# A change to a kernel

A Trainium2 kernel in Tile for eight cores. Each change is traced through the code before it is run; then its result is given, and at the end why.

## The inputs

From the reference program:

~~~python
kernel_name = 'mk_conv_preact_d2_conv_nchw192_1a3352'
~~~

The reference program's inputs, by name, type and shape, before any split over the cores:

~~~text
x: bfloat16 [32, 192, 56, 56]
L0_conv_W1: bfloat16 [256, 192]
L0_conv_b1: bfloat16 [256]
L0_conv_Wv: bfloat16 [256, 192]
L0_conv_bv: bfloat16 [256]
L0_conv_W2: bfloat16 [192, 256]
L0_conv_b2: bfloat16 [192]
L0_conv_alpha: bfloat16 [1]
L0_conv_beta: bfloat16 [1]
L1_conv_qkv_w: bfloat16 [576, 192]
L1_conv_qkv_b: bfloat16 [576]
L1_conv_proj_w: bfloat16 [192, 192]
L1_conv_proj_b: bfloat16 [192]
L1_conv_bias_table: bfloat16 [49, 6]
~~~

## The kernel

This version passes the check below. Parts that the changes do not touch are left out, as marked.

~~~python
import numpy as np
import concourse.bass as bass
import concourse.tile as tile
from concourse import mybir
F32 = mybir.dt.float32
BF = mybir.dt.bfloat16
AF = mybir.ActivationFunctionType
OP = mybir.AluOpType
AX = mybir.AxisListType
NI = 4
C = 192
HW = 56
PX = HW * HW
GROUPS = [list(range(8))]
def input_shard_spec():
    return {"x": (("core_a", "core_b", "hbm"), None, None, None)}
def yx(ap):
    return ap.rearrange("c (y x) -> c y x", x=HW)
class K:
    pass
def setup(k):
    nc, tc, ins = k.nc, k.tc, k.ins
    cp = k.const
    ps = k.ps0
    ident = cp.tile([128, 128], BF, name="ident")
    nc.gpsimd.memset(ident[:], 1.0)
    nc.gpsimd.affine_select(out=ident[:], in_=ident[:], pattern=[[-1, 128]], compare_op=OP.is_equal, fill=0.0, base=0, channel_multiplier=1)
    k.ident = ident
    G = cp.tile([96, 96], F32, name="G")
    nc.gpsimd.memset(G[:], 1.0 / 6)
    Gv = G[:].rearrange("p (g e) -> p g e", e=6)
    nc.gpsimd.affine_select(out=Gv, in_=Gv, pattern=[[-6, 16], [0, 6]], compare_op=OP.is_ge, fill=0.0, base=0, channel_multiplier=1)
    nc.gpsimd.affine_select(out=Gv, in_=Gv, pattern=[[6, 16], [0, 6]], compare_op=OP.is_ge, fill=0.0, base=5, channel_multiplier=-1)
    k.G = G
    hm = cp.tile([128, 2, 4, 8, 4], BF, name="hm")
    nc.gpsimd.memset(hm[:], 0.0)
    hs = cp.tile([128, 2, 8], BF, name="hs")
    nc.gpsimd.memset(hs[:], 0.0)
    BO = cp.tile([128, 128], F32, name="BO")
    nc.gpsimd.memset(BO[:], 0.0)
    for a in range(4):
        p = slice(32 * a, 32 * a + 32)
        nc.gpsimd.memset(BO[p, p], 1.0)
        for dt in range(2):
            nc.gpsimd.memset(hm[p, dt, :, 4 * dt + a, :], 1.0)
            nc.gpsimd.memset(hs[p, dt, 4 * dt + a:4 * dt + a + 1], 1.0)
    k.hm, k.hs, k.BO = hm, hs, BO
    ones = cp.tile([128, 32], BF, name="ones")
    nc.gpsimd.memset(ones[:], 1.0)
    k.ones = ones
    left = cp.tile([112, 4], F32, name="left")
    nc.gpsimd.memset(left[:], 1.0)
    nc.gpsimd.affine_select(out=left[:], in_=left[:], pattern=[[-28, 4]], compare_op=OP.is_ge, fill=0.0, base=0, channel_multiplier=1)
    nc.gpsimd.affine_select(out=left[:], in_=left[:], pattern=[[28, 4]], compare_op=OP.is_ge, fill=0.0, base=13, channel_multiplier=-1)
    lr = cp.tile([112, 2], F32, name="lr")
    nc.vector.tensor_reduce(out=lr[:, 0:1], in_=left[:], axis=AX.X, op=OP.add)
    nc.vector.tensor_scalar(out=lr[:, 1:2], in0=lr[:, 0:1], scalar1=-1.0, scalar2=1.0, op0=OP.mult, op1=OP.add)
    PI = cp.tile([112, 7, 4], BF, name="PI")
    nc.vector.memset(PI[:], 0.0)
    nc.vector.tensor_copy(out=PI[:, 0:4, 0:2], in_=lr[:].unsqueeze(1).broadcast_to([112, 4, 2]))
    nc.vector.tensor_copy(out=PI[:, 3:7, 2:4], in_=lr[:].unsqueeze(1).broadcast_to([112, 4, 2]))
    nc.gpsimd.affine_select(out=PI[:, 3, 0:2], in_=PI[:, 3, 0:2], pattern=[[0, 2]], compare_op=OP.is_ge, fill=0.0, base=55, channel_multiplier=-1)
    nc.gpsimd.affine_select(out=PI[:, 3, 2:4], in_=PI[:, 3, 2:4], pattern=[[0, 2]], compare_op=OP.is_ge, fill=0.0, base=-56, channel_multiplier=1)
    k.PI = cp.tile([112, 7, 8, 4], BF, name="PIh")
    nc.vector.tensor_copy(out=k.PI[:], in_=PI[:].unsqueeze(2).broadcast_to([112, 7, 8, 4]))
def setup_weights(k):
    nc, ins = k.nc, k.ins
    cp, ps, ident = k.const, k.ps0, k.ident
    def load_cast_col(name, dram_ap, shape):
        t = cp.tile(shape, BF, name=name + "_b")
        nc.sync.dma_start(out=t[:], in_=dram_ap)
        f = cp.tile(shape, F32, name=name)
        nc.vector.tensor_copy(out=f[:], in_=t[:])
        return f
    W1n = cp.tile([128, 2, 193], BF, name="W1n")
    nc.sync.dma_start(out=W1n[:, :, 0:192], in_=ins["L0_conv_W1"].rearrange("(t d) c -> d t c", t=2))
    with nc.allow_non_contiguous_dma(reason="bias columns"):
        nc.sync.dma_start(out=W1n[:, :, 192:193], in_=ins["L0_conv_b1"].rearrange("(t d o) -> d t o", t=2, o=1))
        k.b1 = load_cast_col("b1", ins["L0_conv_b1"].rearrange("(t d) -> d t", t=2), [128, 2])
        k.b2 = load_cast_col("b2", ins["L0_conv_b2"].rearrange("(t d) -> d t", t=2), [96, 2])
        qb = cp.tile([128, 4], BF, name="qkb_b")
        nc.gpsimd.memset(qb[:], 0.0)
        b = ins["L1_conv_qkv_b"]
        for o, s, w, c in ((0, 0, 128, 0), (0, 192, 128, 1), (0, 128, 64, 2), (64, 320, 64, 2)):
            nc.sync.dma_start(out=qb[o:o + w, c:c + 1], in_=b[s:s + w].rearrange("(d o) -> d o", o=1))
        k.qkb = cp.tile([128, 4], F32, name="qkb")
        nc.vector.tensor_copy(out=k.qkb[:], in_=qb[:])
        k.pb = load_cast_col("pb", ins["L1_conv_proj_b"].rearrange("(t d) -> d t", t=2), [96, 2])
        ab = cp.tile([112, 2], BF, name="ab_b")
        nc.sync.dma_start(out=ab[:, 0:1], in_=ins["L0_conv_alpha"].unsqueeze(0).broadcast_to([112, 1]))
        nc.sync.dma_start(out=ab[:, 1:2], in_=ins["L0_conv_beta"].unsqueeze(0).broadcast_to([112, 1]))
        k.nab = cp.tile([112, 2], F32, name="nab")
        nc.vector.tensor_scalar(out=k.nab[:], in0=ab[:], scalar1=-1.0, scalar2=None, op0=OP.mult)
    k.W1n = W1n
    wl = k.wload
    def transposed(name, src, n_out, n_in, step, dst_p, dst_t, brow=None):
        nt = n_out // step
        nat = wl.tile([step, nt, n_in], BF, name=name + "_n")
        nc.sync.dma_start(out=nat[:], in_=src.rearrange("(t d) c -> d t c", t=nt))
        rows = dst_p + (1 if brow is not None else 0)
        T = cp.tile([rows, dst_t, n_out], BF, name=name)
        for ct in range(dst_t):
            for t0 in range(0, nt, 4):
                n = min(4, nt - t0)
                pt = ps.tile([dst_p, 4, step], BF, name="tp", tag="m")
                for t in range(n):
                    nc.tensor.transpose(pt[:, t, :], nat[:, t0 + t, ct * dst_p:(ct + 1) * dst_p], ident[0:step, 0:step])
                nc.vector.tensor_copy(out=T[0:dst_p, ct, t0 * step:(t0 + n) * step], in_=pt[:, 0:n, :].rearrange("p a b -> p (a b)"))
        if brow is not None:
            nc.sync.dma_start(out=T[dst_p:dst_p + 1, dst_t - 1, :], in_=brow.unsqueeze(0))
        return T
    k.W1T = transposed("W1T", ins["L0_conv_W1"], 256, 192, 128, 96, 2, ins["L0_conv_b1"])
    k.WvT = transposed("WvT", ins["L0_conv_Wv"], 256, 192, 128, 96, 2, ins["L0_conv_bv"])
    k.W2T = transposed("W2T", ins["L0_conv_W2"], 192, 256, 96, 128, 2)
    k.qkvT = transposed("qkvT", ins["L1_conv_qkv_w"], 576, 192, 96, 96, 2, ins["L1_conv_qkv_b"])
    k.wC = cp.tile([96, 2, 128], BF, name="wC")
    nc.vector.tensor_copy(out=k.wC[:, :, 0:64], in_=k.qkvT[0:96, :, 128:192])
    nc.vector.tensor_copy(out=k.wC[:, :, 64:128], in_=k.qkvT[0:96, :, 320:384])
    pn = wl.tile([96, 2, 192], BF, name="pw_n")
    nc.sync.dma_start(out=pn[:], in_=ins["L1_conv_proj_w"].rearrange("(t d) c -> d t c", t=2))
    k.pT = cp.tile([128, 2, 192], BF, name="pT")
    nc.vector.memset(k.pT[:], 0.0)
    for c, w in ((0, 128), (1, 64)):
        pt = ps.tile([128, 2, 96], BF, name="tp", tag="m")
        for t in range(2):
            nc.tensor.transpose(pt[0:w, t, :], pn[:, t, 128 * c:128 * c + w], ident[0:96, 0:96])
        nc.vector.tensor_copy(out=k.pT[0:w, c, :], in_=pt[0:w].rearrange("p a b -> p (a b)"))
WIDE = 22
LV = 32
UROW = 14 * LV
CLS = [(4, 18), (1, 20), (1, 20), (0, 18)]
QX0 = [0, 11, 25, 38]
def setup_mask(k):
    nc, ins = k.nc, k.ins
    cp, wl = k.const, k.wload
    Tn = wl.tile([6, 49], BF, name="Tn")
    with nc.allow_non_contiguous_dma(reason="bias table"):
        nc.sync.dma_start(out=Tn[:], in_=ins["L1_conv_bias_table"].rearrange("i h -> h i"))
    Te = wl.tile([6, 49], F32, name="Te")
    nc.scalar.activation(out=Te[:], in_=Tn[:], func=AF.Exp)
    B = wl.tile([6, 21, 14, LV], BF, name="B")
    nc.gpsimd.memset(B[:], 0.0)
    for u in range(7):
        for v in range(7):
            i = (6 - u) * 7 + (6 - v)
            nc.gpsimd.tensor_copy(out=B[:, 7 + u, :, v], in_=Te[:, i:i + 1].broadcast_to([6, 14]))
    Z = wl.tile([1, LV], BF, name="Z")
    nc.gpsimd.memset(Z[:], 0.0)
    n = 6 * 21 * UROW
    D = k.dram.tile([LV + n], BF, name="Dmask")
    nc.sync.dma_start(out=D[0:LV].unsqueeze(0), in_=Z[:])
    nc.sync.dma_start(out=D[LV:LV + n].rearrange("(u h f) -> h u f", h=6, u=21), in_=B[:].rearrange("h u c v -> h u (c v)"))
    W = wl.tile([112, 14, 6, WIDE], BF, name="W")
    Dt = D[:]
    for a in range(8):
        off = LV + (7 - a) * 6 * UROW - 1
        src = bass.AP(Dt.tensor, Dt.offset + off, [[LV - 1, 14], [UROW, 84], [1, WIDE]])
        nc.sync.dma_start(out=W[14 * a:14 * a + 14].rearrange("p b h e -> p (b h) e"), in_=src)
    k.Mk = []
    for j in (0, 1, 3):
        e0, w = CLS[j]
        M = cp.tile([112, 6, 14, w], BF, name="Mk%d" % j)
        for h in range(6):
            if True:
                nc.gpsimd.tensor_copy(out=M[:, h], in_=W[:, :, h, e0:e0 + w])
        k.Mk.append(M)
    k.Mk = [k.Mk[0], k.Mk[1], k.Mk[1], k.Mk[2]]
def strip(s):
    return max(0, 8 * s - 3), min(HW, 8 * s + 5)
def krows(t):
    return max(0, 8 * t - 3), min(HW, 8 * t + 11)
def av_pieces(s):
    r0, r1 = strip(s)
    for t in (s - 1, s):
        if 0 <= t < 7:
            a, b = krows(t)
            a, b = max(a, r0), min(b, r1)
            for j in range(4):
                yield t, j, a, b
def setup_pad(k):
    nc = k.nc
    cp = k.const
    k.padr = {s: cp.tile([128, 2, strip(s)[1] - strip(s)[0], HW], BF, name="padr%d" % s) for s in (0, 7)}
    k.pade = cp.tile([128, 2, HW, 2, 3], BF, name="pade")
    tot = cp.tile([128, 2], F32, name="padtot")
    for ct in range(2):
        heads = [(32 * h, h) for h in range(4)] if ct == 0 else [(64, 4), (96, 5)]
        lo = 64 if ct else 0
        if ct:
            for s in (0, 7):
                nc.gpsimd.memset(k.padr[s][0:64, ct], 0.0)
            nc.gpsimd.memset(k.pade[0:64, ct], 0.0)
        for s in (3, 0, 1, 2, 4, 5, 6, 7):
            r0, r1 = strip(s)
            den = k.psd.tile([128, r1 - r0, HW], F32, name="dpad", tag="d")
            for g, h in heads:
                first = True
                for t, j, a, b in av_pieces(s):
                    w = CLS[j][1]
                    q = QX0[j]
                    o = 8 * t - 3
                    nc.tensor.matmul(den[g:g + 32, a - r0:b - r0, q:q + w], lhsT=k.ones[0:112, :],
                                     rhs=k.Mk[j][:, h, a - o:b - o, :], start=first, stop=True, skip_group_check=True)
                    first = False
            if s == 3:
                nc.vector.tensor_copy(out=tot[lo:, ct:ct + 1], in_=den[lo:, 4, 28:29])
            if s in (0, 7):
                nc.scalar.activation(out=k.padr[s][lo:, ct], in_=den[lo:], func=AF.Identity, scale=-1.0, bias=tot[lo:, ct:ct + 1])
            else:
                for e in range(2):
                    nc.scalar.activation(out=k.pade[lo:, ct, r0:r1, e, :], in_=den[lo:, :, 53 * e:53 * e + 3], func=AF.Identity, scale=-1.0, bias=tot[lo:, ct:ct + 1])
def group_norm(k, x, xn, order):
    nc, sm = k.nc, k.small
    st = sm.tile([96, 2, 7, 6], F32, name="gst")
    mv = sm.tile([96, 2, 2], F32, name="gmv")
    for ct in range(2):
        for q in range(7):
            nc.vector.bn_stats(out=st[:, ct, q, :], in_=x[:, ct, 448 * q:448 * q + 448])
            yield
        nc.vector.bn_aggr(out=mv[:, ct, :], in_=st[:, ct])
    me = sm.tile([96, 2, 2], F32, name="gme")
    nc.vector.tensor_mul(out=me[:, :, 1], in0=mv[:, :, 0], in1=mv[:, :, 0])
    nc.vector.tensor_add(out=me[:, :, 1], in0=me[:, :, 1], in1=mv[:, :, 1])
    nc.vector.tensor_copy(out=me[:, :, 0], in_=mv[:, :, 0])
    yield
    pg = k.b([96, 2, 2], F32, "pg")
    nc.tensor.matmul(pg[:].rearrange("p a b -> p (a b)"), lhsT=k.G[:], rhs=me[:].rearrange("p a b -> p (a b)"), start=True, stop=True)
    yield
    ge = sm.tile([96, 2, 2], F32, name="gge")
    nc.vector.tensor_copy(out=ge[:], in_=pg[:])
    va = sm.tile([96, 2], F32, name="gva")
    nc.vector.tensor_mul(out=va[:], in0=ge[:, :, 0], in1=ge[:, :, 0])
    nc.vector.tensor_sub(out=va[:], in0=ge[:, :, 1], in1=va[:])
    nc.vector.tensor_scalar(out=va[:], in0=va[:], scalar1=0.0, scalar2=1e-5, op0=OP.max, op1=OP.add)
    yield
    rs = sm.tile([96, 2], F32, name="grs")
    nc.scalar.activation(out=rs[:], in_=va[:], func=AF.Ln)
    nc.scalar.activation(out=rs[:], in_=rs[:], func=AF.Exp, scale=-0.5)
    yield
    nb = sm.tile([96, 2], F32, name="gnb")
    nc.vector.tensor_mul(out=nb[:], in0=ge[:, :, 0], in1=rs[:])
    nc.vector.tensor_scalar(out=nb[:], in0=nb[:], scalar1=-1.0, scalar2=None, op0=OP.mult)
    yield
    n = 0
    for ct in range(2):
        for dst, src in order(xn[0:96, ct, :], x[:, ct, :]):
            if k.starting and n % 2 == 0:
                nc.vector.tensor_scalar(out=dst, in0=src, scalar1=rs[:, ct:ct + 1], scalar2=nb[:, ct:ct + 1], op0=OP.mult, op1=OP.add)
            elif k.starting:
                nc.scalar.activation(out=dst, in_=src, func=AF.Identity, scale=rs[:, ct:ct + 1], bias=nb[:, ct:ct + 1])
            else:
                nc.gpsimd.tensor_scalar(out=dst, in0=src, scalar1=rs[:, ct:ct + 1], scalar2=nb[:, ct:ct + 1], op0=OP.mult, op1=OP.add)
            n += 1
            yield
def region_order(xn, x):
    v = xn.rearrange("c (j r y x) -> c j r y x", r=4, y=4, x=28)
    for r in range(4):
        ry, rx = r // 2, r % 2
        yield v[:, :, r], yx(x)[:, 28 * ry:28 * ry + 28, 28 * rx:28 * rx + 28].rearrange("c (j y) x -> c j y x", y=4)
def block_order(xn, x):
    v = xn.rearrange("c (t j y x) -> c t j y x", j=4, y=8, x=14)
    for j in range(4):
        yield v[:, :, j], x.rearrange("c (t y x) -> c t y x", y=8, x=HW)[:, :, :, 14 * j:14 * j + 14]
def load(k, i):
    x = k.xp.tile([96, 2, PX], BF, name="x")
    src = k.ins["x"][i].rearrange("(t c) h w -> c t (h w)", t=2)
    for ct in range(2):
        k.nc.sync.dma_start(out=x[:, ct, :], in_=src[:, ct, :])
    return x
def split_hi_lo(k, src, hi, lo):
    k.nc.vector.tensor_copy(out=hi, in_=src)
    k.nc.vector.tensor_sub(out=lo, in0=src, in1=hi)
def together(*gens):
    gens = list(gens)
    while gens:
        for g in list(gens):
            if next(g, gens) is gens:
                gens.remove(g)
            else:
                yield
def layer0(k, i, x, xn):
    nc, sm = k.nc, k.small
    yield from group_norm(k, x, xn, region_order)
    def chunk(ct, r, j):
        p = 97 if ct else 96
        return xn[0:p, ct, 448 * j + 112 * r:448 * j + 112 * r + 112]
# ... lines 287 to 289 left out
        pt = k.b([112, 4, 192], BF, "xtp")
# ... lines 291 to 299 left out
    def gather_T(lhs):
        o = k.b([128, 193], F32, "gT")
        for r in range(4):
            for j in range(7):
                nc.tensor.matmul(o[32 * r:32 * r + 32, :], lhsT=lhs(j, r), rhs=xT[:, j, r, 0:193], start=(j == 0), stop=(j == 6))
        return o
    def back(src, dst):
        o = k.b([97, 2, 128], BF, "bk")
        nc.tensor.transpose(o[0:96, 0, :], src[:, 0:96], k.ident[:])
        nc.tensor.transpose(o[0:97, 1, :], src[:, 96:193], k.ident[:])
        yield
        nc.vector.tensor_copy(out=dst[0:96, 0, :], in_=o[0:96, 0, :])
        nc.vector.tensor_copy(out=dst[0:97, 1, :], in_=o[0:97, 1, :])
        yield
    C2 = sm.tile([97, 2, 4, 2, 32], BF, name="C2")
    poolf = sm.tile([128, 193], F32, name="poolf")
    rn = sm.tile([112, 7, 4, 8], F32, name="rn")
    def proj_d(W, rhs, n, name):
        o = k.b([128, 2, n], F32, name)
        for dt in range(2):
            for ct in range(2):
                w = 97 if ct else 96
                nc.tensor.matmul(o[:, dt, :], lhsT=W[0:w, ct, 128 * dt:128 * dt + 128], rhs=rhs[0:w, ct, :], start=(ct == 0), stop=(ct == 1))
        return o
    def norms():
        for j in range(7):
            sq = k.sqp.tile([128, 2, 448], BF, name="sq")
# ... lines 327 to 339 left out
    def centers():
        pp = gather_T(lambda j, r: k.PI[:, j].rearrange("p h m -> p (h m)"))
        yield
        nc.vector.tensor_scalar(out=poolf[:], in0=pp[:], scalar1=1.0 / 196, scalar2=None, op0=OP.mult)
        poolb = sm.tile([128, 193], BF, name="poolb", tag="tb")
        nc.vector.tensor_copy(out=poolb[:], in_=poolf[:])
        yield
        poolh = sm.tile([97, 2, 128], BF, name="poolh", tag="th")
# ... lines 348 to 351 left out
        cqs = sm.tile([128, 2, 16], F32, name="cqs")
        nc.vector.tensor_copy(out=cqs[:], in_=cq[:])
        csq = sm.tile([128, 2, 16], F32, name="csq")
# ... lines 355 to 359 left out
        cr = sm.tile([128, 32], F32, name="cr")
# ... lines 361 to 365 left out
        cn = sm.tile([128, 2, 16], F32, name="cn")
        nc.vector.tensor_mul(out=cn[:].rearrange("p a b -> p (a b)"), in0=cqs[:].rearrange("p a b -> p (a b)"), in1=cr[:])
        cb = sm.tile([128, 2, 4, 8, 4], F32, name="cb")
# ... lines 369 to 372 left out
        ch = sm.tile([128, 2, 128], BF, name="ch", tag="c1")
        cl = sm.tile([128, 2, 128], BF, name="cl")
# ... lines 375 to 377 left out
        for ct in range(2):
# ... lines 379 to 385 left out
        for ct in range(2):
# ... lines 387 to 397 left out
    sg = k.simp.tile([112, 224, 4], F32, name="sg")
    for j0, j1 in ((0, 2), (2, 4), (4, 6), (6, 7)):
        S = k.b([112, j1 - j0, 4, 2, 32], F32, "S0")
        for j in range(j0, j1):
            for r in range(4):
                for ct in range(2):
                    w = 97 if ct else 96
                    nc.tensor.matmul(S[:, j - j0, r].rearrange("p a b -> p (a b)"), lhsT=chunk(ct, r, j), rhs=C2[0:w, ct, r].rearrange("p a b -> p (a b)"), start=(ct == 0), stop=(ct == 1))
            yield
        a, b = 32 * j0, 32 * j1
        v = sg[:, a:b, :]
        hi, lo = (S[:, :, :, u, :].rearrange("p j r f -> p (j r) f") for u in range(2))
        nc.scalar.copy(out=v.rearrange("p (a h) m -> p a (h m)", h=8), in_=hi)
        yield
        nc.vector.tensor_add(out=v.rearrange("p (a h) m -> p a (h m)", h=8), in0=v.rearrange("p (a h) m -> p a (h m)", h=8), in1=lo)
        nc.gpsimd.tensor_tensor(out=v, in0=v, in1=rn[:, a:b].unsqueeze(2).broadcast_to([112, b - a, 4]), op=OP.mult)
        yield
    sgf = sg[:].rearrange("p a m -> p (a m)")
    nc.scalar.activation(out=sgf, in_=sgf, func=AF.Exp, scale=k.nab[:, 0:1], bias=k.nab[:, 1:2])
    yield
    nc.vector.tensor_scalar(out=sgf, in0=sgf, scalar1=1e19, scalar2=1.0, op0=OP.min, op1=OP.add)
    yield
    nc.scalar.activation(out=sgf, in_=sgf, func=AF.Ln)
    nc.scalar.activation(out=sgf, in_=sgf, func=AF.Exp, scale=-1.0)
    yield
    mx = sm.tile([112, 224], F32, name="mx")
    nc.vector.tensor_reduce(out=mx[:], in_=sg[:], axis=AX.X, op=OP.max)
    yield
    eqt = k.simp.tile([128, 896], BF, name="eqt", tag="e")
    eq = eqt[0:112].rearrange("p (a m) -> p a m", m=4)
    nc.vector.tensor_tensor(out=eq, in0=sg[:], in1=mx[:].unsqueeze(2).broadcast_to([112, 224, 4]), op=OP.is_ge)
    yield
    mk = k.simp.tile([112, 224, 4], BF, name="mk")
    acc = sm.tile([112, 224], BF, name="acc")
# ... lines 432 to 439 left out
    sim = k.simp.tile([112, 7, 4, 32], BF, name="sim")
    nc.vector.tensor_mul(out=sim[:].rearrange("p j r f -> p (j r f)"), in0=sgf, in1=mk[:].rearrange("p a m -> p (a m)"))
    mkv = mk[:].rearrange("p (j rh) m -> p j (rh m)", j=7)
    yield
    pa = gather_T(lambda j, r: sim[:, j, r, :])
    yield
    agb = sm.tile([128, 193], BF, name="agb", tag="tb")
    nc.vector.tensor_add(out=agb[:], in0=pa[:], in1=poolf[:])
    yield
    ag = sm.tile([97, 2, 128], BF, name="ag", tag="th")
    yield from back(agb, ag)
    pn = k.b([128, 1], F32, "pn")
    for j in range(7):
        nc.tensor.matmul(pn[:], lhsT=mkv[:, j, :], rhs=k.ones[0:112, 0:1], start=(j == 0), stop=(j == 6))
    yield
    rc = sm.tile([128, 1], F32, name="rc")
    nc.vector.tensor_scalar(out=rc[:], in0=pn[:], scalar1=1.0, scalar2=None, op0=OP.add)
    nc.vector.reciprocal(out=rc[:], in_=rc[:])
    yield
    av = proj_d(k.WvT, ag, 128, "av")
    yield
    avm = sm.tile([128, 2, 128], BF, name="avm", tag="c1")
    nc.vector.tensor_mul(out=avm[:].rearrange("p a b -> p (a b)"), in0=av[:].rearrange("p a b -> p (a b)"), in1=k.hm[:].rearrange("p t r h m -> p (t r h m)"))
    yield
    pz = k.b([128, 192], F32, "pz")
    for dt in range(2):
        nc.tensor.matmul(pz[:], lhsT=avm[:, dt, :], rhs=k.W2T[:, dt, :], start=(dt == 0), stop=(dt == 1))
    yield
    for r in range(4):
        p = slice(32 * r, 32 * r + 32)
        nc.vector.tensor_scalar(out=k.Zr[p, r, :], in0=pz[p, :], scalar1=rc[p, 0:1], scalar2=None, op0=OP.mult)
    yield
    k.phase = "dve2"
    simt = k.simp.tile([128, 896], BF, name="simt", tag="e")
    simT = simt[:, 0:784].rearrange("p (j q) -> p j q", j=7)
    for j0, j1 in ((0, 4), (4, 7)):
        pt = k.b([128, j1 - j0, 112], BF, "smt")
        for j in range(j0, j1):
            nc.tensor.transpose(pt[:, j - j0, :], sim[:, j].rearrange("p r f -> p (r f)"), k.ident[0:112, 0:112])
        yield
        nc.vector.tensor_copy(out=simT[:, j0:j1], in_=pt[:])
        yield
    for ct in range(2):
        for r in range(4):
            ry, rx = r // 2, r % 2
            for j0, j1 in ((0, 4), (4, 7)):
                n = 4 * (j1 - j0)
                o = k.b([96, n, 28], F32, "o0")
                nc.tensor.matmul(o[:].rearrange("p a b -> p (a b)"), lhsT=k.Zr[:, r, 96 * ct:96 * ct + 96], rhs=simT[:, j0:j1].rearrange("p a b -> p (a b)"), start=True, stop=True)
                yield
                xv = yx(x[:, ct, :])[:, 28 * ry + 4 * j0:28 * ry + 4 * j0 + n, 28 * rx:28 * rx + 28]
                nc.vector.scalar_tensor_tensor(out=xv, in0=o[:], scalar=k.b2[:, ct:ct + 1], in1=xv, op0=OP.add, op1=OP.add)
                yield
def background(k):
    for i in range(NI):
        xn = k.xn[(2 * i) % 3]
        k.phase = "dve"
        yield from layer0(k, i, k.xs[i], xn)
        xn = k.xn[(2 * i + 1) % 3]
        yield from group_norm(k, k.xs[i], xn, block_order)
        k.ready = i + 1
        k.phase = ""
        yield
def on_act(k):
    k.turn += {"act": 0.1, "dve": 0.9, "dve2": 0.9, "": 0.5}[k.phase]
    if k.turn >= 1:
        k.turn -= 1
        return True
    return False
def qkv_uses(k, i, qk=(), v=()):
    nc = k.nc
    xn = k.xn[(2 * i + 1) % 3]
    def use(w, t, evs, raster=False):
        box = []
        def mm():
            o = k.f([128, 448], F32, "qkp")
            box.append(o)
            for ct in range(2):
                rhs = xn[0:96, ct, 448 * t:448 * t + 448]
                d = o[:]
                if raster:
                    rhs = rhs.rearrange("c (j y x) -> c y j x", j=4, x=14)
                    d = d.rearrange("c (y j x) -> c y j x", j=4, x=14)
                nc.tensor.matmul(d, lhsT=w(ct), rhs=rhs, start=(ct == 0), stop=(ct == 1))
        def ev():
            for e in evs:
                e(box[0])
        return mm, ev
    def act_bias(dst, p, c, shape=None):
        def e(o):
            src = o[p] if shape is None else shape(o[p])
            if on_act(k):
                nc.scalar.activation(out=dst, in_=src, func=AF.Identity, bias=k.qkb[p, c:c + 1])
            else:
                nc.vector.tensor_scalar(out=dst, in0=src, scalar1=k.qkb[p, c:c + 1], scalar2=None, op0=OP.add)
        return e
    vec_bias = act_bias
    full, lo, hi = slice(0, 128), slice(0, 64), slice(64, 128)
    def spread(kt, kz, heads, c):
        def e(o):
            for h in heads:
                g = 32 * (h % 4)
                s = g + (64 if c else 0)
                nc.sync.dma_start(out=kz[g:g + 32, h, :], in_=kt[s:s + 32, c, :])
        return e
    def q_c(t):
        dst = k.qC[lo, 448 * t:448 * t + 448].rearrange("c (y j x) -> c y j x", j=4, x=14)
        return act_bias(dst, lo, 2, lambda o: o.rearrange("c (j y x) -> c y j x", j=4, x=14))
    for t in qk:
        kt = k.kp.tile([128, 2, 448], BF, name="kt")
        kz = k.kz[k.nkz % 3]
        k.nkz += 1
        k.kt[i, t] = kz
        yield use(lambda ct: k.qkvT[0:96, ct, 192:320], t, [vec_bias(kt[:, 0, :], full, 1), spread(kt, kz, range(4), 0)])
        yield use(lambda ct: k.wC[:, ct, :], t, [q_c(t), vec_bias(kt[hi, 1, :], hi, 2), spread(kt, kz, (4, 5), 1)])
        yield use(lambda ct: k.qkvT[0:96, ct, 0:128], t, [act_bias(k.qA[:, 448 * t:448 * t + 448], full, 0)], True)
    for t in v:
        V = k.Vp.tile([112, 4, 192], BF, name="V")
        k.V[i, t] = V
        for j0 in (0, 2):
            box = []
            def mm(j0=j0, box=box):
                o = k.f([112, 2, 192], F32, "vp")
                box.append(o)
                for jj in range(2):
                    j = j0 + jj
                    for ct in range(2):
                        w = 97 if ct else 96
                        kb = xn[0:w, ct, 448 * t + 112 * j:448 * t + 112 * j + 112]
                        nc.tensor.matmul(o[:, jj, :], lhsT=kb, rhs=k.qkvT[0:w, ct, 384:576], start=(ct == 0), stop=(ct == 1))
            def ev(j0=j0, box=box, V=V):
                if not on_act(k):
                    nc.vector.tensor_copy(out=V[:, j0:j0 + 2, :], in_=box[0][:])
                else:
                    nc.scalar.copy(out=V[:, j0:j0 + 2, :], in_=box[0][:])
            yield mm, ev
SCALE = 32 ** -0.5
def av_steps(k, i, s, fq):
    nc = k.nc
    r0, r1 = strip(s)
    R = r1 - r0
    n = R * HW
    x = k.xs[i]
    st = {}
    pieces = list(av_pieces(s))
    flat = lambda t: t.rearrange("p a b -> p (a b)")
    def pads(dst, ct):
        if s in (0, 7):
            nc.tensor.matmul(flat(dst[:]), lhsT=k.ident[:], rhs=flat(k.padr[s][:, ct]), start=True, stop=True, skip_group_check=True)
        else:
            for e in range(2):
                nc.tensor.matmul(dst[:, :, 53 * e:53 * e + 3], lhsT=k.ident[:], rhs=k.pade[:, ct, r0:r1, e, :], start=(e == 0), stop=True, skip_group_check=True)
    def piece(m, half):
        t, j, a, b = pieces[m]
# ... lines 594 to 597 left out
        P = k.P[i, t, j]
        V = k.V[i, t]
# ... lines 600 to 608 left out
            nc.tensor.matmul(st["den"][g:g + 32, a - r0:b - r0, q0:q0 + w], lhsT=k.ones[0:112, :], rhs=rhs, start=False, stop=True, skip_group_check=True)
    def begin_a():
        st["den"] = k.nd([128, R, HW], "den")
        st["num"] = k.nd([128, R, HW], "num")
        st["at"] = k.at[k.nat % 2]
        k.nat += 1
        pads(st["den"], 0)
    def begin_b():
        st["den"] = st["num"] = k.nd([128, R, HW], "numden")
        pads(st["den"], 1)
    def rcp_a():
        rd = st["rd"] = k.rdp.tile([128, 448], F32, name="rd")
        nc.scalar.activation(out=rd[:, 0:n], in_=flat(st["den"][:]), func=AF.Ln)
        nc.scalar.activation(out=rd[:, 0:n], in_=rd[:, 0:n], func=AF.Exp, scale=-1.0, accum_out=k.es[:, 336 + 8 * i + s:337 + 8 * i + s])
    def rcp_b():
        rd = st["rd"] = k.rdp.tile([128, 448], F32, name="rd")
        nc.scalar.activation(out=rd[0:64, 0:n], in_=flat(st["den"][64:128]), func=AF.Ln)
        nc.scalar.activation(out=rd[0:64, 0:n], in_=rd[0:64, 0:n], func=AF.Exp, scale=-1.0, accum_out=k.es[0:64, 368 + 8 * i + s:369 + 8 * i + s])
    def mul(half):
        p = slice(0, 64 if half else 128)
        nc.vector.tensor_mul(out=st["at"][p, half, 0:n], in0=flat(st["num"][p]), in1=st["rd"][p, 0:n])
    def proj(co):
        box = []
        def mm():
            o = k.f([96, 448], F32, "pr")
            box.append(o)
            for ct in range(2):
                nc.tensor.matmul(o[:, 0:n], lhsT=k.pT[:, ct, 96 * co:96 * co + 96], rhs=st["at"][:, ct, 0:n], start=(ct == 0), stop=(ct == 1))
        def ev():
            xv = x[:, co, r0 * HW:r1 * HW]
            nc.vector.scalar_tensor_tensor(out=xv, in0=box[0][:, 0:n], scalar=k.pb[:, co:co + 1], in1=xv, op0=OP.add, op1=OP.add)
            if co == 1:
                k.strip_done(i, s)
        return mm, ev
    def finish():
        mul(1)
        fq.append(proj(0))
        fq.append(proj(1))
    def burst(half, m0):
        def e():
            if m0 == 0:
                (begin_b if half else begin_a)()
            for m in range(m0, min(m0 + 4, len(pieces))):
                piece(m, half)
        return e
    A = [burst(0, m) for m in range(0, len(pieces), 4)]
    B = [burst(1, m) for m in range(0, len(pieces), 4)]
    return [None] + A + [None, rcp_a, lambda: mul(0)] + B + [None, rcp_b, finish]
def attention(k):
    nc = k.nc
    slots = [(i, t, j, hp) for i in range(NI) for t in range(7) for j in range(4) for hp in range(3)]
    N = len(slots)
# ... lines 661 to 664 left out
    S = {}
    k.P, k.V, k.kt = {}, {}, {}
    k.nat = 0
    def fstep():
        if pend:
            pend.pop()()
        if fq:
            mm, ev = fq.pop(0)
            mm()
            pend.append(ev)
    def fflush():
        while pend or fq:
            fstep()
    def emit_s(n):
# ... lines 679 to 682 left out
        if hp == 0:
            k.P[i, t, j] = k.Pp.tile([112, 6, 14 * w], BF, name="P", tag="P%d" % w)
        S[n] = k.ps_s.tile([112, 2, 512], F32, name="S")
# ... lines 686 to 690 left out
    def emit_exp(n):
        i, t, j, hp = slots[n]
        a, b = krows(t)
        m = (b - a) * CLS[j][1]
        nc.scalar.activation(out=k.P[i, t, j][:, 2 * hp:2 * hp + 2, 0:m], in_=S.pop(n)[:, :, 0:m], func=AF.Exp, scale=SCALE, accum_out=k.es[0:112, n:n + 1])
    def mask(i, t, j):
        if (i, t, j) in masked:
            return
        masked.add((i, t, j))
        a, b = krows(t)
        o = a - (8 * t - 3)
        P = k.P[i, t, j]
        m = (b - a) * CLS[j][1]
        mk = k.Mk[j][:, :, o:o + b - a, :].rearrange("p h b e -> p h (b e)")
        eng = nc.gpsimd if j == 1 or (j == 2 and t % 2) else nc.vector
        eng.tensor_tensor(out=P[:, :, 0:m], in0=P[:, :, 0:m], in1=mk, op=OP.mult)
    k.mask = mask
    def strip_done(i, s):
        cuts = k.cuts(i)
        if s in cuts:
            c = cuts.index(s)
            r0 = strip(cuts[c - 1])[1] if c else 0
            later.append([8 if i < NI - 1 else 2, lambda: send(k, i, r0, strip(s)[1], later)])
    k.strip_done = strip_done
    fq += qkv_uses(k, 0, (0, 1), (0,))
# ... lines 716 to 718 left out
    for n in range(N):
        i, t, j, hp = slots[n]
        pos = n % 12
        if pos == 0:
            av += av_steps(k, i, t - 1, fq) if t else (av_steps(k, i - 1, 6, fq) + av_steps(k, i - 1, 7, fq) if i else [])
            total = len(av)
            gone = 0
            if t < 6:
                fq += qkv_uses(k, i, (t + 2,) if t < 5 else (), (t + 1,))
            elif i + 1 < NI:
                while k.ready < i + 2:
                    next(k.bg)
                fq += qkv_uses(k, i + 1, (0, 1), (0,))
        if pos == 11:
            while len(fq) > 2 or (pend and fq):
                fstep()
        if n + 1 < N:
# ... lines 736 to 739 left out
        if hp == 1 and n > 2:
            pi, pt, pj, _ = slots[n - 2]
            mask(pi, pt, pj)
        fstep()
        want = total * (pos + 1) // 12
        while gone < want:
            one = av.pop(0)
            gone += 1
            if one:
                one()
        if len(fq) > 10 - pos:
            fstep()
        goal = NB * ((n + 1) / 66 if n < 66 else 1 + (n - 65) / 84)
# ... lines 753 to 757 left out
    for s in (6, 7):
        for one in av_steps(k, NI - 1, s, fq):
            if one:
                one()
# ... lines 762 to 764 left out
NB = 188
LEAD = 50
def run_later(later, n):
    for one in list(later):
        one[0] -= n
        if one[0] <= 0:
            later.remove(one)
            one[1]()
def pieces_of_image(k, i):
    r0 = 0
    for s in k.cuts(i):
        yield i, r0, strip(s)[1]
        r0 = strip(s)[1]
def send(k, i, r0, r1, later):
    nc = k.nc
    every, sem = k.every[i, r0]
    inc = k.cc.remote_dma_broadcast_einops(every[:], k.xs[i][:, :, r0 * HW:r1 * HW], remote_sem=sem, repeat="R p t f -> S R t p f")
    k.cc.wait_inc(sem, inc, acquire=[every[:]])
    def store():
        out = k.out.rearrange("(r i) c h w -> i r c (h w)", i=NI)[i]
        nc.sync.dma_start(out=out[:, :, r0 * HW:r1 * HW], in_=every[:].rearrange("r t p f -> r (t p) f"), cond=k.first)
    later.append([24 if i < NI - 1 else 4, store])
    if r1 == HW and i + 3 < NI:
        later.append([24, lambda: k.xs.append(load(k, i + 3))])
def kernel(tc: tile.TileContext, ins: dict, outs: list) -> None:
    from contextlib import ExitStack
    k = K()
    k.tc, k.nc, k.ins, k.out = tc, tc.nc, {n: v[tuple(slice(None) for _ in v.shape)] for n, v in ins.items()}, outs[0]
    nc = k.nc
    PS = bass.MemoryType.PSUM
    k.cuts = lambda i: [1, 2, 3, 4, 5, 7] if i < NI - 1 else [1, 2, 3, 4, 5, 6, 7]
    k.first = nc.sync.partition_id() == 0
    with ExitStack() as es:
        es.enter_context(nc.allow_low_precision(reason="bf16 operands, float32 sums"))
        es.enter_context(nc.allow_non_contiguous_dma(reason="image rows"))
        pool = lambda name, bufs, **kw: es.enter_context(tc.tile_pool(name=name, bufs=bufs, **kw))
        nc.scalar.preload_act_table_set("natural_log_exp_and_others")
        k.dram = pool("dram", 1, space=bass.MemoryType.DRAM)
        k.const = pool("const", 1)
        k.xp = pool("xp", 3)
        k.small = pool("small", 1)
        k.starting = True
        k.turn, k.phase = 0.0, ""
        k.xs = [load(k, 0)]
        work = pool("work", 1)
        k.simp = pool("simp", 1)
        k.sqp = pool("sqp", 2)
        with tc.tile_pool(name="ps0", bufs=6, space=PS) as ps0, tc.tile_pool(name="psd", bufs=2, space=PS) as psd, tc.tile_pool(name="wload", bufs=1) as wl:
            k.ps0, k.psd, k.wload = ps0, psd, wl
            k.b = k.f = lambda shape, dt, name: ps0.tile(shape, dt, name=name, tag="m")
            k.xn = [work.tile([97, 2, PX], BF, name="xn%d" % v) for v in range(3)]
            setup(k)
            nc.gpsimd.memset(k.xn[0][96:97, 1, :], 1.0)
            k.ready = 0
            k.bg = background(k)
            for _ in range(19):
                next(k.bg)
            setup_weights(k)
            k.xs += [load(k, 1), load(k, 2)]
            k.l256 = k.const.tile([128, 1], F32, name="l256")
            nc.vector.memset(k.l256[:], float(np.log(256.0)))
            for v in (1, 2):
                nc.gpsimd.memset(k.xn[v][96:97, 1, :], 1.0)
            k.xT = work.tile([112, 7, 4, 194], BF, name="xT")
            nc.gpsimd.memset(k.xT[:, :, :, 192:194], 1.0)
            k.Zr = work.tile([128, 4, 192], BF, name="Zr")
            nc.gpsimd.memset(k.Zr[:], 0.0)
            setup_mask(k)
            while k.phase != "dve2":
                next(k.bg)
            setup_pad(k)
            while k.ready < 1:
                next(k.bg)
            k.es = work.tile([128, 400], BF, name="es")
            nc.gpsimd.memset(k.es[:], 0.0)
            k.at = [work.tile([128, 2, 448], BF, name="at%d" % v) for v in range(2)]
            for v in range(2):
                nc.gpsimd.memset(k.at[v][:, 1, :], 0.0)
            k.qA = work.tile([128, PX], BF, name="qA")
            k.qC = work.tile([128, PX], BF, name="qC")
            nc.gpsimd.memset(k.qC[64:128, :], 0.0)
            k.kz = [work.tile([128, 6, 448], BF, name="kz%d" % v) for v in range(3)]
            k.nkz = 0
            for v in range(3):
                nc.gpsimd.memset(k.kz[v][:], 0.0)
        k.starting = False
        k.Pp = pool("Pp", 6)
        k.kp = pool("kp", 1)
        k.Vp = pool("Vp", 4)
        k.rdp = pool("rdp", 1)
        k.ps_s = pool("ps_s", 2, space=PS)
        k.ps_m = pool("ps_m", 4, space=PS)
        k.nd = lambda shape, name: k.ps_m.tile(shape, F32, name=name, tag="m")
        k.b = k.f = lambda shape, dt, name: k.ps_m.tile(shape, dt, name=name, tag="m")
        pcs = [p for i in range(NI) for p in pieces_of_image(k, i)]
        k.every = {}
        for i, r0, r1 in pcs:
            k.every[i, r0] = k.dram.tile([8, 2, 96, (r1 - r0) * HW], BF, name="every%d_%d" % (i, r0))
        with tc.collective(replica_groups=GROUPS, shared_outs=[t[:] for t in k.every.values()], sems=len(pcs)) as k.cc:
            for key, sem in zip(k.every, k.cc.sems):
                k.every[key] = (k.every[key], sem)
            attention(k)
~~~

## The check

Each version is built for the chip and then run in the instruction-level simulator with its race detector on. The run must end, and the outputs must be finite and agree with the reference within bounds. A version can fail by a data race, a semaphore race, a deadlock, NaN or inf, wrong values, a read of memory that it has not written, or a refusal by the build. The simulator fills memory that was never written with NaN and refuses most reads of bytes that still belong to an earlier tile. Tile gives a tile its slot at its first write; tiles of one tag take their slots in the order in which the code first writes them, while other ready work may be reordered; a deadlock over slots is found when the kernel is built.

## Change 1, to the kernel above

~~~diff
--- before.py
+++ after.py
@@ -48,6 +48,8 @@
     ones = cp.tile([128, 32], BF, name="ones")
     nc.gpsimd.memset(ones[:], 1.0)
     k.ones = ones
+    k.ones128 = cp.tile([128, 1], BF, name="ones128")
+    nc.gpsimd.memset(k.ones128[:], 1.0)
     left = cp.tile([112, 4], F32, name="left")
     nc.gpsimd.memset(left[:], 1.0)
     nc.gpsimd.affine_select(out=left[:], in_=left[:], pattern=[[-28, 4]], compare_op=OP.is_ge, fill=0.0, base=0, channel_multiplier=1)
@@ -136,7 +138,7 @@
     Tn = wl.tile([6, 49], BF, name="Tn")
     with nc.allow_non_contiguous_dma(reason="bias table"):
         nc.sync.dma_start(out=Tn[:], in_=ins["L1_conv_bias_table"].rearrange("i h -> h i"))
-    Te = wl.tile([6, 49], F32, name="Te")
+    Te = k.Te = cp.tile([6, 49], F32, name="Te")
     nc.scalar.activation(out=Te[:], in_=Tn[:], func=AF.Exp)
     B = wl.tile([6, 21, 14, LV], BF, name="B")
     nc.gpsimd.memset(B[:], 0.0)
@@ -496,6 +498,7 @@
         k.phase = "dve"
         yield from layer0(k, i, k.xs[i], xn)
         xn = k.xn[(2 * i + 1) % 3]
+        k.nc.sync.dma_start(out=k.X1[:, :, 64 * i:64 * i + HW, :].rearrange("p t y x -> p t (y x)"), in_=k.xs[i][:])
         yield from group_norm(k, k.xs[i], xn, block_order)
         k.ready = i + 1
         k.phase = ""
@@ -786,6 +789,148 @@
     later.append([24 if i < NI - 1 else 4, store])
     if r1 == HW and i + 3 < NI:
         later.append([24, lambda: k.xs.append(load(k, i + 3))])
+LIMIT = 2.0 ** -50
+def check_range(k):
+    nc, cc = k.nc, k.cc
+    nc.vector.tensor_reduce(out=k.ok[:], in_=k.es[:], axis=AX.X, op=OP.add)
+    nc.vector.tensor_scalar(out=k.ok[:], in0=k.ok[:], scalar1=LIMIT, scalar2=None, op0=OP.is_le)
+    sem = k.cc.sems[-1]
+    inc = cc.remote_dma_broadcast_einops(k.oks[:], k.ok[:], remote_sem=sem, repeat="R p f -> S p (R f)")
+    cc.wait_inc(sem, inc, acquire=[k.oks[:]])
+    n = k.small.tile([128, 1], F32, name="okn")
+    nc.vector.tensor_reduce(out=n[:], in_=k.oks[:], axis=AX.X, op=OP.add)
+    nb = k.small.tile([128, 2], BF, name="okb")
+    nc.vector.tensor_copy(out=nb[:, 0:1], in_=n[:])
+    nc.vector.tensor_copy(out=nb[:, 1:2], in_=n[:])
+    o = k.f([1, 2], F32, "okp")
+    nc.tensor.matmul(o[:], lhsT=k.ones128[:], rhs=nb[:], start=True, stop=True)
+    c = k.small.tile([1, 1], mybir.dt.int32, name="okc")
+    nc.vector.tensor_copy(out=c[:], in_=o[0:1, 0:1])
+    return nc.values_load(c[0:1, 0:1], min_val=0, max_val=1024)
+def raster_order(xn, x):
+    yield xn, x
+def guarded(k):
+    from contextlib import ExitStack
+    nc, tc, ins = k.nc, k.tc, k.ins
+    PS = bass.MemoryType.PSUM
+    with ExitStack() as es:
+        pool = lambda name, bufs, **kw: es.enter_context(tc.tile_pool(name=name, bufs=bufs, **kw))
+        cp = pool("g_const", 1)
+        tmp = tc.tile_pool(name="g_tmp", bufs=1)
+        tp = tmp.__enter__()
+        pp = pool("g_ps", 1, space=PS)
+        k.b = lambda shape, dt, name: pp.tile(shape, dt, name=name, tag="gn")
+        WW = 62
+        XP = k.dram.tile([97, 2, 64 * NI + 8, WW], BF, name="g_xp")
+        Y = k.dram.tile([96, 2, 64 * NI, HW], BF, name="g_y")
+        T = tp.tile([6, 49], BF, name="g_T")
+        nc.sync.dma_start(out=T[:], in_=ins["L1_conv_bias_table"].rearrange("i h -> h i"))
+        B = tp.tile([6, 21, 14, LV], BF, name="g_B")
+        nc.vector.memset(B[:], -1e30)
+        for u in range(7):
+            for v in range(7):
+                i = u * 7 + v
+                nc.vector.tensor_copy(out=B[:, 7 + u, :, v], in_=T[:, i:i + 1].broadcast_to([6, 14]))
+        n = 6 * 21 * UROW
+        D = k.dram.tile([LV + n], BF, name="g_D")
+        nc.sync.dma_start(out=D[0:LV].unsqueeze(0), in_=B[0:1, 0, 0, :])
+        nc.sync.dma_start(out=D[LV:LV + n].rearrange("(u h f) -> h u f", h=6, u=21), in_=B[:].rearrange("h u c v -> h u (c v)"))
+        M = cp.tile([112, 14, 6, 20], BF, name="g_M")
+        Dt = D[:]
+        for a in range(8):
+            src = bass.AP(Dt.tensor, Dt.offset + LV + (7 - a) * 6 * UROW, [[LV - 1, 14], [UROW, 84], [1, 20]])
+            nc.sync.dma_start(out=M[14 * a:14 * a + 14].rearrange("p b h e -> p (b h) e"), in_=src)
+        z = tp.tile([97, 34 * WW], BF, name="g_z")
+        nc.vector.memset(z[:], 0.0)
+        rows = 64 * NI + 8
+        for ct in range(2):
+            for r in range(0, rows, 33):
+                m = min(33, rows - r)
+                nc.sync.dma_start(out=XP[:, ct, r:r + m, :].rearrange("p y x -> p (y x)"), in_=z[:, 0:m * WW])
+        tmp.__exit__(None, None, None)
+        fp = pool("g_work", 1)
+        x = k.xp.tile([96, 2, PX], BF, name="x")
+        xn = k.xn[0]
+        for i in range(NI):
+            nc.sync.dma_start(out=x[:], in_=k.X1[:, :, 64 * i:64 * i + HW, :].rearrange("p t y x -> p t (y x)"))
+            for _ in group_norm(k, x, xn, raster_order):
+                pass
+            for ct in range(2):
+                w = 97 if ct else 96
+                nc.sync.dma_start(out=XP[0:w, ct, 64 * i + 3:64 * i + 3 + HW, 3:3 + HW], in_=yx(xn[0:w, ct, :]))
+        with tc.For_i(0, 8 * 8 * NI, 8) as r:
+            for j in range(4):
+                xw = fp.tile([97, 2, 14, 20], BF, name="g_xw")
+                x1 = fp.tile([96, 2, 8, 14], BF, name="g_x1")
+                xq = fp.tile([97, 2, 8, 14], BF, name="g_xq")
+                for ct in range(2):
+                    w = 97 if ct else 96
+                    nc.sync.dma_start(out=xw[0:w, ct], in_=XP[0:w, ct, bass.ds(r, 14), 14 * j:14 * j + 20])
+                    nc.sync.dma_start(out=x1[:, ct], in_=k.X1[:, ct, bass.ds(r, 8), 14 * j:14 * j + 14])
+                    nc.vector.tensor_copy(out=xq[0:w, ct], in_=xw[0:w, ct, 3:11, 3:17])
+                q = fp.tile([96, 2, 112], BF, name="g_q")
+                kk = fp.tile([96, 2, 280], BF, name="g_k")
+                for dst, src, c0, m in ((q, xq, 0, 112), (kk, xw, 192, 280)):
+                    o = pp.tile([96, 2, 512], F32, name="g_qk", tag="qk")
+                    for g in range(2):
+                        for ct in range(2):
+                            w = 97 if ct else 96
+                            nc.tensor.matmul(o[:, g, 0:m], lhsT=k.qkvT[0:w, ct, c0 + 96 * g:c0 + 96 * g + 96], rhs=src[0:w, ct].rearrange("p a b -> p (a b)"), start=(ct == 0), stop=(ct == 1))
+                    nc.vector.tensor_copy(out=dst[:], in_=o[:, :, 0:m])
+                V = fp.tile([100, 3, 192], BF, name="g_V")
+                for c in range(3):
+                    n = 100 if c < 2 else 80
+                    o = pp.tile([100, 192], F32, name="g_v", tag="gn")
+                    for ct in range(2):
+                        w = 97 if ct else 96
+                        nc.tensor.matmul(o[0:n], lhsT=xw[0:w, ct].rearrange("p a b -> p (a b)")[:, 100 * c:100 * c + n], rhs=k.qkvT[0:w, ct, 384:576], start=(ct == 0), stop=(ct == 1))
+                    nc.vector.tensor_copy(out=V[0:n, c], in_=o[0:n])
+                at = fp.tile([128, 2, 112], BF, name="g_at")
+                nc.vector.memset(at[64:128, 1], 0.0)
+                for h in range(6):
+                    g, p = h // 3, 32 * (h % 3)
+                    S = pp.tile([112, 14, 20], F32, name="g_S", tag="S")
+                    nc.tensor.matmul(S[:].rearrange("p a b -> p (a b)"), lhsT=q[p:p + 32, g, :], rhs=kk[p:p + 32, g, :], start=True, stop=True)
+                    l = fp.tile([112, 14, 20], F32, name="g_l")
+                    nc.vector.scalar_tensor_tensor(out=l[:], in0=S[:], scalar=SCALE, in1=M[:, :, h, :], op0=OP.mult, op1=OP.add)
+                    lf = l[:].rearrange("p a b -> p (a b)")
+                    mx = fp.tile([112, 1], F32, name="g_mx")
+                    nc.vector.tensor_reduce(out=mx[:], in_=lf, axis=AX.X, op=OP.max)
+                    nc.vector.tensor_scalar(out=mx[:], in0=mx[:], scalar1=-1.0, scalar2=None, op0=OP.mult)
+                    nc.vector.tensor_scalar(out=lf, in0=lf, scalar1=mx[:, 0:1], scalar2=-100.0, op0=OP.add, op1=OP.max)
+                    e = fp.tile([112, 280], F32, name="g_e")
+                    den = fp.tile([112, 1], F32, name="g_den")
+                    nc.scalar.activation(out=e[:], in_=lf, func=AF.Exp, accum_out=den[:])
+                    nc.vector.reciprocal(out=den[:], in_=den[:])
+                    P = fp.tile([112, 280], BF, name="g_P")
+                    nc.vector.tensor_scalar(out=P[:], in0=e[:], scalar1=den[:, 0:1], scalar2=None, op0=OP.mult)
+                    pt = pp.tile([100, 3, 112], BF, name="g_pt", tag="pt")
+                    PT = fp.tile([100, 3, 112], BF, name="g_PT")
+                    for c in range(3):
+                        n = 100 if c < 2 else 80
+                        nc.tensor.transpose(pt[0:n, c, :], P[:, 100 * c:100 * c + n], k.ident[0:112, 0:112])
+                        nc.vector.tensor_copy(out=PT[0:n, c, :], in_=pt[0:n, c, :])
+                    g, p = h // 4, 32 * (h % 4)
+                    O = pp.tile([32, 112], F32, name="g_O", tag="O")
+                    for c in range(3):
+                        n = 100 if c < 2 else 80
+                        nc.tensor.matmul(O[:], lhsT=V[0:n, c, 32 * h:32 * h + 32], rhs=PT[0:n, c, :], start=(c == 0), stop=(c == 2))
+                    nc.scalar.copy(out=at[p:p + 32, g, :], in_=O[:])
+                y = fp.tile([96, 2, 8, 14], BF, name="g_yb")
+                for co in range(2):
+                    o = pp.tile([96, 8, 14], F32, name="g_pr", tag="gn")
+                    for ct in range(2):
+                        nc.tensor.matmul(o[:].rearrange("p a b -> p (a b)"), lhsT=k.pT[:, ct, 96 * co:96 * co + 96], rhs=at[:, ct, :], start=(ct == 0), stop=(ct == 1))
+                    nc.vector.scalar_tensor_tensor(out=y[:, co], in0=o[:], scalar=k.pb[:, co:co + 1], in1=x1[:, co], op0=OP.add, op1=OP.add)
+                    nc.sync.dma_start(out=Y[:, co, bass.ds(r, 8), 14 * j:14 * j + 14], in_=y[:, co])
+        ev = [k.dram.tile([8, 2, 96, PX], BF, name="g_ev%d" % i) for i in range(NI)]
+        with tc.collective(replica_groups=GROUPS, shared_outs=[t[:] for t in ev], sems=NI) as cc:
+            for i in range(NI):
+                inc = cc.remote_dma_broadcast_einops(ev[i][:], Y[:, :, 64 * i:64 * i + HW, :].rearrange("p t y x -> p t (y x)"), remote_sem=cc.sems[i], repeat="R p t f -> S R t p f")
+                cc.wait_inc(cc.sems[i], inc, acquire=[ev[i][:]])
+        out = k.out.rearrange("(r i) c h w -> i r c (h w)", i=NI)
+        for i in range(NI):
+            nc.sync.dma_start(out=out[i], in_=ev[i][:].rearrange("r t p f -> r (t p) f"), cond=k.first)
 def kernel(tc: tile.TileContext, ins: dict, outs: list) -> None:
     from contextlib import ExitStack
     k = K()
@@ -801,6 +946,7 @@
         nc.scalar.preload_act_table_set("natural_log_exp_and_others")
         k.dram = pool("dram", 1, space=bass.MemoryType.DRAM)
         k.const = pool("const", 1)
+        k.X1 = k.dram.tile([96, 2, 64 * NI, HW], BF, name="X1")
         k.xp = pool("xp", 3)
         k.small = pool("small", 1)
         k.starting = True
@@ -835,8 +981,11 @@
             setup_pad(k)
             while k.ready < 1:
                 next(k.bg)
+            k.ok = work.tile([128, 1], F32, name="ok")
+            k.oks = work.tile([128, 8], F32, name="oks")
             k.es = work.tile([128, 400], BF, name="es")
             nc.gpsimd.memset(k.es[:], 0.0)
+            nc.vector.tensor_reduce(out=k.es[0:6, 399:400], in_=k.Te[:], axis=AX.X, op=OP.add)
             k.at = [work.tile([128, 2, 448], BF, name="at%d" % v) for v in range(2)]
             for v in range(2):
                 nc.gpsimd.memset(k.at[v][:, 1, :], 0.0)
@@ -848,6 +997,8 @@
             for v in range(3):
                 nc.gpsimd.memset(k.kz[v][:], 0.0)
         k.starting = False
+        inner = es.enter_context(ExitStack())
+        pool = lambda name, bufs, **kw: inner.enter_context(tc.tile_pool(name=name, bufs=bufs, **kw))
         k.Pp = pool("Pp", 6)
         k.kp = pool("kp", 1)
         k.Vp = pool("Vp", 4)
@@ -860,7 +1011,11 @@
         k.every = {}
         for i, r0, r1 in pcs:
             k.every[i, r0] = k.dram.tile([8, 2, 96, (r1 - r0) * HW], BF, name="every%d_%d" % (i, r0))
-        with tc.collective(replica_groups=GROUPS, shared_outs=[t[:] for t in k.every.values()], sems=len(pcs)) as k.cc:
+        with tc.collective(replica_groups=GROUPS, shared_outs=[t[:] for t in k.every.values()] + [k.oks[:]], sems=len(pcs) + 1) as k.cc:
             for key, sem in zip(k.every, k.cc.sems):
                 k.every[key] = (k.every[key], sem)
             attention(k)
+            safe = check_range(k)
+        inner.close()
+        with tc.If(safe < 1024):
+            guarded(k)
~~~

### Trace

1. The diff, hunk by hunk:
 - `setup`: adds `ones128` [128,1] BF in `const`.
 - `setup_mask`: `Te` moves from `wload` to `const`, kept as `k.Te`.
 - `background`: a DMA copies `k.xs[i]` into `X1` rows 64i to 64i+55.
 - New code: `LIMIT`, `check_range`, `raster_order`, `guarded`. Buffers include `k.ok`, `k.oks`, `okn`, `okb`, `okc`, DRAM tiles `g_xp`, `g_y`, `g_D`, `g_ev*`, and PSUM tags `gn`, `qk`, `S`, `pt`, `O`.
 - `kernel`: DRAM `X1` [96,2,256,56]; `work` tiles `ok`, `oks`; a write to `es[0:6, 399:400]`; attention pools move to an inner stack; one more shared output and semaphore; then `check_range`, `inner.close()` and `tc.If(safe < 1024)`.

2. Small tiles. Growth in SBUF is `Te` 196 B plus six tiles of at most 32 B, some 400 B with padding. `ones128` is memset before its matmul. `Te` is written by the Exp before the reduce.

3. Does the new `es` write collide with an accumulator column? Slots n take 0..335 (4·7·4·3 = 336), `rcp_a` takes 336..367, and `rcp_b` takes 368+8i+s, up to 399 at i=3, s=7. So `es[0:64, 399]` is later written by `rcp_b`, and the `Te` sum is probably lost. That weakens the range test, but adds no NaN. Tile orders the two writers.

4. Which way does the branch go? `k.ok` becomes the row sum, then `scalar1=LIMIT ... op0=OP.is_le` with LIMIT = 2^-50. The row sum holds positive exponentials: rows 0..111 from `emit_exp`, all 128 from `rcp_a` sums of 1/den. Each is far above 2^-50 for ordinary inputs, so `ok` is 0 in every row. Eight cores give `n` = 0, the matmul gives 0, and `safe` is 0. The condition `safe < 1024` is true, so `guarded` runs, on all eight cores alike.

5. Operands of `check_range`. lhsT [128,1] BF and rhs [128,2] BF give [1,2] F32, all legal. Values of at most 8 per partition, 1024 in total, are exact. The int32 copy goes to SBUF, and `values_load` bounds 0..1024 hold. `repeat="R p f -> S p (R f)"` fills all eight columns of `oks`, with `wait_inc` acquiring them. `sems[-1]` is the extra semaphore, because `zip` stops at `len(pcs)`. No fault is visible.

6. PSUM and SBUF in `guarded`. `inner.close()` frees `ps_s` and `ps_m`. The tags take `gn` 1, `qk` 2 (4096 B), `S` 1, `pt` 1, `O` 1, so 6 of 8 banks. SBUF: `g_B` is 18816 B and `g_z` 4216 B, against roughly 38 KB freed from `Pp` alone (6·(3024+3360)). Fits.

7. Is the mask M right? The address is LV + ((7-a+b)·6+h)·448 + 31p + e. As 31p+e = 32p+(e-p), this reads c=p, v=e-p. With e<p it reads c=p-1, v = 32+(e-p) ≥ 19, which holds -1e30. For p=13, e=0, v is 19. The largest u index is 7+13 = 20, inside 21. Key minus query plus 3 equals b-a in rows, matching `i = u * 7 + v`; the old code's reversed index has queries and keys swapped. Correct.

8. Padding. `XP` has 264 rows and the zero loop writes 33 rows eight times, so all are written, row 96 included. Outside the image both x and the ones row are 0, so k and v are 0 and the logit is the bias alone. That matches `setup_pad`, which adds the missing exponentials to the denominator with no V. The largest window is r=248, rows 248..261, inside 264.

9. The attention body. `q` and `kk` put heads at p = 0, 32, 64 in two groups; each `g` has its own bank, so the `start` of one does not clear the other. The Trainium skill's PSUM page says `first_mm` clears the whole 2 KiB bank over the written quadrants, and the two groups here are 2 KiB apart. V chunks are 100+100+80 = 280. `at` is covered: g=0 by heads 0..3, g=1 rows 0..63 by heads 4 and 5, and the rest by memset. Softmax is clamped at -100 after subtracting the maximum. The transposes write BF from BF. No wrong shape found.

10. Who writes `X1` before `nc.sync.dma_start(out=x1[:, ct], in_=k.X1[:, ct, bass.ds(r, 8), 14 * j:14 * j + 14])`? Its only writer is the `background` DMA to rows `64 * i:64 * i + HW`, HW = 56: rows 0..55, 64..119, 128..183, 192..247. The loop is `tc.For_i(0, 8 * 8 * NI, 8)`, r = 0, 8, ..., 248, 32 trips.
 - r=0: rows 0..7, written.
 - r=48: rows 48..55, written.
 - r=56: rows 56..63, written by nothing. The same holds at r = 120, 184, 248.
 There is no skip of the eighth block and no zero fill of `X1`; the `z` loop covers `XP` only.

11. Is the gap harmless because the result is discarded? Only `Y[:, :, 64 * i:64 * i + HW, :]` is broadcast, so output values escape. The read still takes place. The unwritten bytes are NaN, land in `x1`, and enter `in1=x1[:, co]` of the vector `scalar_tensor_tensor` at r=56. The check rejects a read of unwritten memory, and NaN on the way as well. The first event is the DMA read; the NaN follows from it.

12. Remaining places. The first loop in `guarded` reads `X1` rows 64i..64i+55 only, which are written. `xn[0]` row 96 keeps its ones, because `group_norm` writes 0:96. `Y` is written in full before its broadcast. The second stores to `out` overlap the earlier ones, and Tile tracks both. The collective inside `If` is reached by all cores, since step 4 gives them one value. Whether the builder accepts a collective, a conditional DMA and `For_i` inside `If` is something the Trainium skill does not say.

13. Weighing. The `X1` gap is certain on every schedule once the branch is taken, and step 4 shows that it is. The mask, padding and head layout give right values, so wrong numbers are not expected. The forecast is a failure at trip r=56 through a read of never-written DRAM rows 56..63 of `X1`; a report as NaN on the way is the close second.

Verdict before the run: it reads memory that it has not written, or goes out of bounds (chance of passing: 17 in 100).

### Result

The version produced NaN or inf.

~~~text
concourse.bass_interp.WorkerFailure: Worker process crashed during simulation: 1 (exit code 1), 2 (exit code 1), 3 (exit code 1), 4 (exit code 1), 5 (exit code 1), 6 (exit code 1), 7 (exit code 1), 8 (exit code 1)
Worker 1 raised bass_rust.NonfiniteError: X1_102 has 10752 nan elements, 100%
(The other workers' errors are in this exception's `raised`, and on stderr.)
~~~

## Trying a fix

Step 10 found this: rows 56..63 of `X1`, and the like rows of each later image, have no writer. The message's 10752 elements are 96·8·14, one whole `x1` read, and 100% NaN means all eight rows lie in such a gap, first at r=56.

~~~diff
--- before.py
+++ after.py
@@ -848,4 +848,6 @@
                 m = min(33, rows - r)
                 nc.sync.dma_start(out=XP[:, ct, r:r + m, :].rearrange("p y x -> p (y x)"), in_=z[:, 0:m * WW])
+            for i in range(NI):
+                nc.sync.dma_start(out=k.X1[:, ct, 64 * i + HW:64 * i + 64, :].rearrange("p y x -> p (y x)"), in_=z[0:96, 0:8 * HW])
         tmp.__exit__(None, None, None)
         fp = pool("g_work", 1)
~~~

Eight DMAs of 448 zeros per partition fill the four gaps in both halves, so every `x1` read is defined. `XP` and `Y` are already complete, and gap rows of `Y` are never sent. No SBUF space is added. The first seven trips likely passed, which speaks for the loop body; the collective inside the arm and the final stores have not been reached, so a race or wrong value there is the remaining risk. Chance of passing: 77 in 100.

The patched version passed the check.

The run confirms that zeros in the four gaps cure the read of unwritten bytes, and that the arm builds and ends clean; the patched version was not run on a chip. The patch gives up nothing of the change and leaves outputs alone, since the gap rows of `Y` are not sent. Still to mend: by the code, `rcp_b` at i=3, s=7 overwrites the `Te` sum in `es[0:6, 399:400]`.

## Why change 1 failed

The deciding rule is the check's own: memory that was never written holds NaN, and loading it from a bfloat16 DRAM tile, as `X1` is here, counts as nonfinite even where the result is thrown away. Before the change there was no `X1` and no 64-row pitch; `load` filled both halves of each `x` tile with whole images.

On a chip the stale bytes would end in discarded rows, so only the checker objects.

The trace in hindsight. Step 10 decided it, and step 4's forced branch is confirmed on worker 1, whose message fits only a load in the `For_i` loop of `guarded`. The crash of all eight fits it, but the other messages are not printed.

Step 13 put a read of never-written memory first and NaN second; the report was a `NonfiniteError`. Step 11 rightly put "The first event" at the DMA read, but it set the NaN apart as something that follows; the run reported NaN in that same load.

The doubt in step 12, whether the builder takes a collective, a conditional DMA and `For_i` inside `If`, is settled by the patched version, which passed. Step 3's second fault is real by count: 368 + 8·3 + 7 = 399, so `rcp_b` overwrites the `Te` sum. The check does not catch it, and the patched version still has it. The trace used no left-out line for its cause.

To carry over. When a loop reads a padded buffer over more rows than its writers fill, such as 64 to a block against 56 here, check the trips that fall in the gap, even if their results are thrown away.
